# A change to a kernel

A Trainium2 kernel in raw Bass. Each change is traced through the code before it is run; then its result is given, and at the end why.

## The inputs

The reference program's inputs, by name, type and shape:

~~~text
L0_attn_hidden_states: float32 [4, 512, 512]
L0_attn_Wq: float32 [512, 2048]
L0_attn_Wk: float32 [512, 2048]
L0_attn_Wv: float32 [512, 2048]
L0_attn_Wo: float32 [2048, 512]
L0_attn_bo: float32 [512]
L0_ffn_gate_w: float32 [8, 512]
L0_ffn_gate_proj_w: float32 [8, 256, 512]
L0_ffn_up_proj_w: float32 [8, 256, 512]
L0_ffn_down_proj_w: float32 [8, 512, 256]
L0_c: float32 [4, 512]
L0_wmod: float32 [512, 3072]
L1_attn_W_in: float32 [1024, 512]
L1_attn_W_out: float32 [512, 1024]
L1_attn_A_theta: float32 [2, 512, 16]
L1_attn_B_real: float32 [2, 512, 16]
L1_attn_B_imag: float32 [2, 512, 16]
L1_attn_C_real: float32 [2, 512, 16]
L1_attn_C_imag: float32 [2, 512, 16]
L1_attn_norm_w: float32 [512]
L1_ffn_w_gate: float32 [512, 2048]
L1_ffn_w_up: float32 [512, 2048]
L1_ffn_w_down: float32 [2048, 512]
L1_c: float32 [4, 512]
L1_wmod: float32 [512, 3072]
~~~

## The kernel

This version passes the check below. Parts that the changes do not touch are left out, as marked.

~~~python
from contextlib import ExitStack
import concourse.bass as bass
from concourse import mybir
F32 = mybir.dt.float32
F32R = mybir.dt.float32r
BF16 = mybir.dt.bfloat16
I32 = mybir.dt.int32
U32 = mybir.dt.uint32
ALU = mybir.AluOpType
ACT = mybir.ActivationFunctionType
AX_X = mybir.AxisListType.X
P = 128
NB = 4
S = 512
H = 512
NT = S // P
NC = H // P
GA = 8
GE = 8
GD = 4
# ... lines 21 to 26 left out
HI, LO = 0, 1
# ... lines 28 to 34 left out
def layernorms(stage, g, b):
    nxt = {"A": 1, "B": 2}.get(stage)
    if stage == "C":
        return (2, b + 2) if b < 2 else (3, b - 2)
    if isinstance(g, int) and g == 0 and b < 2:
        return {"A": 0, "B": 1, "D": 3}[stage], b + 2
    if nxt and isinstance(g, int) and g == 7 and b >= 2:
        return nxt, b - 2
    return None
def ln_index(k, b):
    return k * NB + b
def routed(stage, g, b):
    if stage == "A" and isinstance(g, int) and g == GA - 1 and b == 3:
        return 0
    if stage == "B" and isinstance(g, int) and g == 0 and b < 3:
        return b + 1
    return None
def tail_of(stage, g, b):
    if b > 0:
        return (stage, g, b - 1) if stage != "C" else None
    if isinstance(g, int) and g == 0:
# ... lines 56 to 73 stand in the diff
                    n += 1
# ... lines 75 to 80 stand in the diff
    return g * (NB * NT) + (RING[("tail", stage, 1, b)] - NB * NT)
def ring_before(stage, g, b):
    tail = tail_of(stage, g, b)
    if tail is None:
        return None
    if isinstance(g, int):
        return RING[("tail", *tail)]
    if b > 0:
        return ring_at(stage, g, b - 1)
    return g * (NB * NT) + (RING[("tail", stage, 0, 3)] - NB * NT)
# ... lines 91 to 105 left out
def build(nc, x_in, wa, wbe, wdn, winout, coef, cT, wmod0, wmod1, gwT, bo, norm_w, out, rows_d):
    with ExitStack() as ctx:
# ... lines 108 to 112 left out
        hT = sb("hT", [P, 2, NC, NB * S], F32R)
        stage = sb("stage", [P, 2, 1024])
        tmp = sb("tmp", [P, 2, S])
# ... lines 116 to 139 left out
        def shared(makers):
            outs = []
            for maker in makers:
                with ExitStack() as part:
                    outs.append(maker(lambda name, shape, dt=F32: part.enter_context(
# ... lines 145 to 162 left out
        def over_d(a):
            return (a("hh", [P, 4, S]), a("mx", [P, S]), a("fl", [P, 6, S], BF16), a("ad", [P, 4, 2, S], F32R))
        ((wm, cin), (kt, vt, qt, ot, kvb, rr, bor), (sg, pr, ab, Wd, crow, sqj, ct),
         (hh, mx, fl, ad)) = shared([over_pro, over_a, over_b, over_d])
# ... lines 167 to 174 left out
        ab4 = xn
# ... lines 176 to 202 left out
        ring_full = sem("ring_full")
        ring_read = sem("ring_read")
        ring_done = sem("ring_done")
        ln_chain = sem("ln_chain")
        xn_ready = sem("xn_ready")
# ... lines 208 to 246 left out
        d_h = sem("d_h_done")
        d_abs = sem("d_abs_done")
        d_sp = sem("d_sparsify_chain")
# ... lines 250 to 253 left out
        NSP = 17
        @block.sync
        def _(sp):
# ... lines 257 to 265 left out
            def raw(n, j, src, size):
                if not (isinstance(n, int) and n < 2):
                    sp.wait_ge(split_done, n - 1)
                sp.dma_start(stage[:, j % 2, 0:size], src).then_inc(stage_full[j % 2], 16)
# ... lines 270 to 334 left out
            def store(b):
                sp.wait_ge(ring_done, RING[("tail", "D", GD - 1, b)] + NT)
# ... lines 337 to 344 left out
        def _(pe):
            def mm3(o, lhs, rhs, start, stop, **kw):
                pe.matmul(o, lhs(HI), rhs(HI), start=start, stop=False, **kw)
                pe.matmul(o, lhs(HI), rhs(LO), start=False, stop=False, **kw)
                return pe.matmul(o, lhs(LO), rhs(HI), start=False, stop=stop, **kw)
            def hcol(c, b, t):
                return lambda s: hT[:, s, c, b * S + t * P:b * S + (t + 1) * P]
            def hrow(c, b):
                return lambda s: hT[:, s, c, b * S:(b + 1) * S]
            def ring_slot(n, par):
                if not (isinstance(n, int) and n < 2):
                    pe.wait_ge(ring_read, n - 1)
                return TAIL[par]
# ... lines 358 to 373 stand in the diff
                pe.wait_ge(gw_ready, 1)
                o = ring_slot(n, n % 2)
                for t in range(NT):
                    for c in range(NC):
                        last = mm3(o[:, t * 8:(t + 1) * 8], hcol(c, b, t), lambda s, c=c: gw[:, s, c, :],
# ... lines 379 to 387 stand in the diff
            def pro():
                pe.wait_ge(silu_c, 1)
                cols, rows = COL_KIND, ROW_PART
                for n in range(12):
# ... lines 392 to 394 left out
                    if kind in cols:
                        k, sc = 2 * layer + cols[kind] // 2, cols[kind] % 2
                        o = bank[0 if k == 0 else 1]
                        for m in range(NC):
                            at = ((k % 4) * 2 + sc) * 16 + m * NB
                            for c in range(NC):
                                last = pe.matmul(o[:, at:at + NB], w[:, c, m * P:(m + 1) * P],
                                                 scT[:, layer, c, :], start=c == 0, stop=c == NC - 1)
                        last.then_inc(col_full, 1)
                    if (layer, kind) in rows:
# ... lines 405 to 407 left out
                        for c in range(NC):
                            last = pe.matmul(bank[6 + i % 2][0:NB, :], scT[:, layer, c, :], w[:, c, :],
# ... lines 410 to 417 stand in the diff
                if b == 0:
                    pe.wait_ge(split_done, g * NSA + 4)
                for t in range(NT):
                    o = ring_slot(n0 + t, par_of("A", g, b, t))
# ... lines 422 to 424 left out
                    last.then_inc(ring_full, 1)
            def tails(stage_, g, b):
                tail = tail_of(stage_, g, b)
                if tail is None:
                    return
                n0 = ring_before(stage_, g, b)
                {"A": tail_a, "B": tail_b, "D": tail_d}[tail[0]](tail[1], tail[2], n0)
            def step_a(g, b):
                s = g * NB + b
                first = isinstance(g, int) and g == 0
                if first:
# ... lines 436 to 440 left out
                def accumulate(t):
                    pe.wait_ge(pj_lo, s * 6 + (t + 1))
                    if t == 0 and not (first and b == 0):
# ... lines 444 to 450 left out
                for t in range(NT):
                    if not (first and b == 0 and t < 2):
# ... lines 453 to 461 left out
                for pair in range(2):
                    pe.wait_ge(pj_lo, s * 6 + (3 + pair))
                    for c in range(NC):
                        last = mm3(bank[pair][:, :], lambda h, c=c: wq[:, h, c, pair * P:(pair + 1) * P],
                                   hrow(c, b), c == 0, c == NC - 1)
# ... lines 467 to 473 stand in the diff
                    for pair in range(2):
                        mm3(bank[banks[pair]][:, :], lambda h: kvb[:, h, pair, kind, :],
                            lambda h: qt[:, h, pair, :], True, True).then_inc(nn_full, 1)
                extras("A", g, b)
            def tail_b(e, b, n0):
# ... lines 479 to 482 left out
                for t in range(NT):
                    o = ring_slot(n0 + t, par_of("B", e, b, t))
# ... lines 485 to 487 left out
                    last.then_inc(ring_full, 1)
            def step_b(e, b):
                s = e * NB + b
                first = isinstance(e, int) and e == 0
                if first:
                    need_h(1, b)
                for i in range(2):
                    if b == 0:
                        pe.wait_ge(split_done, e * NSB + (BASE_B + i + 1))
                    if first and b == 0:
# ... lines 498 to 501 left out
                    for u, o, full in ((0, bank[i], bg_full), (1, bank[4 + i], bu_full)):
                        for c in range(NC):
# ... lines 504 to 510 stand in the diff
                        half, ic = n // 8, n % 8
                        pe.wait_ge(m_scaled, n + 1)
# ... lines 513 to 516 left out
                        for j in range(2):
                            m = 2 * half + j
# ... lines 519 to 521 left out
            def step_c(b):
# ... lines 523 to 526 left out
                tails("C", 0, b)
                for t in range(NT):
                    n = NT * b + t
                    if n >= 6:
                        pe.wait_ge(y_read, n - 5)
                    for c in range(NC):
# ... lines 533 to 539 stand in the diff
                if b == 0:
                    pe.wait_ge(split_done, g * NSD + (BASE_D + 6))
                for t in range(NT):
                    o = ring_slot(n0 + t, par_of("D", g, b, t))
# ... lines 544 to 546 left out
                    last.then_inc(ring_full, 1)
            def step_d(g, b):
                s = g * NB + b
                first = isinstance(g, int) and g == 0
                if first:
                    need_h(3, b)
                if first and b == 0:
                    pe.wait_ge(y_read, NT * NB)
                for r in range(4):
                    if b == 0:
                        pe.wait_ge(split_done, g * NSD + (BASE_D + r + 1))
                    if not (first and b == 0 and r < 2):
                        pe.wait_ge(d_h, s * 4 + (r - 1))
                    for u, o, full in ((0, bank[r % 2], dg_full), (1, bank[4 + r % 2], du_full)):
                        for c in range(NC):
# ... lines 562 to 569 stand in the diff
        @block.scalar
        def _(act):
            def load_row(stage_, g, b):
                kind = {"A": R_GA0, "B": R_GB0, "D": R_GB1}[stage_]
                if stage_ == "A" and isinstance(g, int) and g == 0:
                    if b == 0:
                        act.wait_ge(rows_stored, 16)
                    if b >= 2:
                        act.wait_ge(ring_read, RING[("tail", "A", 0, b - 2)] + NT)
                elif isinstance(g, int) and g == 0 and b < 2:
                    prev = {"B": ("A", GA - 1), "D": ("B", GE - 1)}[stage_]
                    act.wait_ge(ring_read, RING[("tail", *prev, b + 2)] + NT)
                elif b >= 2:
                    act.wait_ge(ring_read, ring_at(stage_, g, b - 2) + NT)
                elif isinstance(g, int):
                    act.wait_ge(ring_read, RING[("tail", stage_, g - 1, b + 2)] + NT)
                else:
                    act.wait_ge(ring_read, g * (NB * NT) + (RING[("tail", stage_, 0, b + 2)] - NB * NT + NT))
                act.dma_start(row[:, b % 2, :], rows_d[kind, b, :].partition_broadcast(P)) \
                    .then_inc(row_full[b % 2], 16)
            def wsplit(count, j, dst, size):
                act.wait_ge(stage_full[j % 2], count)
                act.activation(dst, stage[:, j % 2, 0:size], ACT.Copy).then_inc(split_hi, 1)
# ... lines 593 to 595 left out
            def split_b(e, j):
                dst = (W2[:, 0:1024], W2[:, 2048:3072], Wd[:, HI, 0, :], Wd[:, HI, 1, :])[j]
                wsplit(e * 32 + (8 * BASE_B + 16 * (j // 2 + 1)), j, dst, (1024, 1024, 512, 512)[j])
            def split_d(g, j):
                w = (W1a, W1a, W1b, W1b)[j] if j < 4 else None
# ... lines 601 to 614 stand in the diff
                    act.activation(tmp[:, n % 2, :], TAIL[n % 2][:, :], ACT.Identity,
                                   scale=modc[:, k, 1, c, b:b + 1], bias=modc[:, k, 0, c, b:b + 1]) \
                        .then_inc(ring_read, 1)
                    act.wait_ge(ring_read, n + 1)
                    act.activation(hT[:, HI, c, b * S:(b + 1) * S], tmp[:, n % 2, :], ACT.Copy) \
                        .then_inc(h_hi, 1)
            def router(b):
# ... lines 622 to 630 stand in the diff
            def pro():
                for b in range(NB):
                    act.dma_start(x[:, b * NT:(b + 1) * NT, :], x_in[b].rearrange("(t p) n -> p t n", p=P)) \
                        .then_inc(x_in_s[b], 16)
                act.wait_ge(small_loaded, 32)
# ... lines 636 to 645 stand in the diff
                elif b > 0:
                    act.wait_ge(y_read, NT * b)
                act.dma_start(crow[:, which, :], rows_d[R_P1 + which, b, :].partition_broadcast(P)) \
                    .then_inc(crow_full[which], 16)
            def ln_c_rows(stage_, g, b):
                ln = layernorms(stage_, g, b)
                if ln and ln[0] == 2:
                    crows(0, ln[1])
                    crows(1, ln[1])
            def out_hi(s, pair):
                act.wait_ge(o_num, s * 2 + (pair - 1))
                act.activation(ot[:, HI, pair, :], bank[6 + pair][:, :], ACT.Copy).then_inc(o_hi, 1)
            def step_a(g, b):
                s = g * NB + b
                first = isinstance(g, int) and g == 0
                last = isinstance(g, int) and g == GA - 1
                load_row("A", g, b)
                for t in range(NT):
                    act.wait_ge(pj_full, s * 6 + (t + 1))
                    if not (first and b == 0 and t < 2):
                        act.wait_ge(kvmm, s * 4 + (t - 1))
                    act.activation(kt[:, t % 2, HI, :], bank[t % 2][:, 0:256], ACT.Relu)
                    act.activation(vt[:, t % 2, HI, :, 0:P],
# ... lines 669 to 673 left out
                if tail_of("A", g, b):
                    out_hi(s, 0)
                    out_hi(s, 1)
                for pair in range(2):
                    act.wait_ge(pj_full, s * 6 + (5 + pair))
# ... lines 679 to 684 stand in the diff
                kv = bank[4][:, 0:2 * VW].rearrange("p (a n) -> p a n", a=2)
                for lo in (0, HD):
                    q = slice(lo, lo + HD)
# ... lines 688 to 693 stand in the diff
                        split_b(0, 1)
                    else:
                        split_a(g + 1, 2)
                if b == 0 and not first:
                    act.wait_ge(ring_full, ring_before("A", g, b) + NT)
                    split_a(g, 3)
                extras("A", g, b)
            def step_b(e, b):
                s = e * NB + b
                first = isinstance(e, int) and e == 0
                load_row("B", e, b)
                if first and b == 0:
# ... lines 706 to 708 left out
                for i in range(2):
                    act.wait_ge(bg_full, s * 2 + (i + 1))
                    if not (first and b == 0):
                        act.wait_ge(b_p, s * 2 + (i - 1))
                    act.activation(sg[:, i, :], bank[i][:, :], ACT.Silu).then_inc(b_silu, 1)
# ... lines 714 to 719 stand in the diff
                    act.wait_ge(b_p, s * 2 + (i + 1))
                    act.activation(ab[:, HI, i, :], pr[:, i, :], ACT.Copy).then_inc(b_hi, 1)
# ... lines 722 to 728 stand in the diff
                        m = (b - 1) + j
                        act.wait_ge(m_used, 8 * (m // 2 + 1))
                        act.activation(M[:, HI, m, :], bank[6 + j][:, :], ACT.Copy).then_inc(m_hi, 1)
            def step_c(b):
                ln_c_rows("C", 0, b)
                crows(2, b)
                for t in range(NT):
# ... lines 736 to 738 left out
                        act.wait_ge(y_read, NT * b)
                    if n > 0:
# ... lines 741 to 755 stand in the diff
                    split_d(0, 3)
                for r in range(4):
                    act.wait_ge(dg_full, s * 4 + (r + 1))
                    if first and b == 0 and r == 0:
                        act.wait_ge(ring_done, RING[("tail", "B", GE - 1, 3)] + NT)
                    if not (first and b == 0):
                        act.wait_ge(d_lo, s * 4 + (r - 3))
                    act.activation(hh[:, r, :], bank[r % 2][:, :], ACT.Silu).then_inc(d_silu, 1)
# ... lines 764 to 780 stand in the diff
                    act.wait_ge(c_add, NT * NB)
                for r in range(4):
                    act.wait_ge(d_sp, s * NSP + (NSP - 3 + r))
                    act.activation(ad[:, r, HI, :], hh[:, r, :], ACT.Copy).then_inc(d_hi, 1)
# ... lines 785 to 789 left out
        def _(dve):
# ... lines 791 to 797 left out
            def take(n, par, after_act=False):
                if after_act:
                    dve.wait_ge(ring_read, n)
                dve.wait_ge(ring_full, n + 1)
                if not (isinstance(n, int) and n < 2):
                    dve.wait_ge(ring_done, n - 1)
# ... lines 804 to 807 left out
                    seq(dve.tensor_tensor(na[:, :], ve[:, :], rstd[:, :], ALU.mult), "ln")
# ... lines 809 to 812 left out
            def ln_stats(k, b, t):
                if t == 0:
                    if k == 0:
                        dve.wait_ge(x_in_s[b], 16)
                    elif k == 3:
                        dve.wait_ge(c_add, NT * (b + 1))
                    else:
                        prev = {1: ("A", GA - 1), 2: ("B", GE - 1)}[k]
# ... lines 821 to 832 stand in the diff
                    dve.wait_ge(pq_add, NT * NB)
                for t in range(NT):
                    last = dve.tensor_scalar(xn[:, t, :], x[:, b * NT + t, :], mv[:, t, 0:1], rstd[:, t:t + 1],
                                             ALU.subtract, ALU.mult)
# ... lines 837 to 843 stand in the diff
                        dve.tensor_tensor(xn[:, t, :], xn[:, t, :], crow[:, 0, :], ALU.mult).then_inc(pq_mul, 1)
# ... lines 845 to 847 left out
            def router(b):
                n = RING[("rt", b)]
                take(n, n % 2, True)
                dve.tensor_copy(tmp[:, n % 2, 0:NT * 8], TAIL[n % 2][:, 0:NT * 8]).then_inc(ring_read, 1)
                dve.wait_ge(ring_done, n + 1)
# ... lines 853 to 872 left out
            def late(stage_, g, b):
                ln = layernorms(stage_, g, b)
                if ln:
                    ln_gated(*ln)
                rt = routed(stage_, g, b)
                if rt is not None:
                    router(rt)
            def pro():
# ... lines 881 to 887 left out
                seq(dve.tensor_tensor(cin[:, 1, :, :], cin[:, 1, :, :], cin[:, 2, :, :], ALU.subtract), "p")
# ... lines 889 to 894 stand in the diff
                    src = bank[0 if k == 0 else 1][:, (k * 2 + sc) * 16:(k * 2 + sc + 1) * 16] \
# ... lines 896 to 933 left out
                dve.memset(vt[:, :, HI, :, P:VW].bitcast(F32), 1.0)
# ... lines 935 to 947 stand in the diff
                    return
                n0 = ring_before(stage_, g, b) if stage_ != "end" else RING[("tail", "D", GD - 1, 3)]
                ts, tg, tb = tail
                key = RING[("tail", ts, tg if isinstance(tg, int) else 1, tb)]
                par = (key + t) % 2
                if t == 0:
                    rn0 = {"A": 0, "B": NB * GA, "D": NB * (GA + GE)}[ts]
                    dve.wait_ge(row_full[tb % 2], tg * 32 + (8 * rn0 + 16 * (tb // 2 + 1)))
                take(n0 + t, par, t == 0)
                if ts == "B":
                    dve.scalar_tensor_tensor(out=tmp[:, par, :], in0=TAIL[par][:, :],
                                             scalar=rwe[:, tb * NT + t:tb * NT + t + 1], in1=row[:, tb % 2, :],
                                             op0=ALU.mult, op1=ALU.mult).then_inc(ring_read, 1)
                elif ts == "A" and isinstance(tg, int) and tg == GA - 1:
                    if t == 0 and tb == 0:
                        dve.wait_ge(bo_loaded, 16)
                    link(dve.tensor_tensor(tmp[:, par, :], TAIL[par][:, :], bor[:, :], ALU.add),
                         bo_add, tb * NT + t + 1)
                    dve.tensor_tensor(tmp[:, par, :], tmp[:, par, :], row[:, tb % 2, :], ALU.mult) \
                        .then_inc(ring_read, 1)
                else:
                    dve.tensor_tensor(tmp[:, par, :], TAIL[par][:, :], row[:, tb % 2, :], ALU.mult) \
                        .then_inc(ring_read, 1)
# ... lines 971 to 978 left out
            def out_lo(s, pair):
                dve.wait_ge(o_hi, s * 2 + (pair - 1))
                dve.tensor_tensor(ot[:, LO, pair, :], bank[6 + pair][:, :],
# ... lines 982 to 987 stand in the diff
                                             in1=kt[:, t % 2, HI, :].bitcast(F32), op0=ALU.max, op1=ALU.subtract)
                    dve.tensor_tensor(vt[:, t % 2, LO, :, 0:P],
                                      bank[t % 2][:, 256:512].rearrange("p (a n) -> p a n", a=2),
                                      vt[:, t % 2, HI, :, 0:P].bitcast(F32), ALU.subtract).then_inc(pj_lo, 1)
                    if tail_of("A", g, b):
                        if t == 0:
# ... lines 994 to 1003 stand in the diff
                                             in1=qt[:, HI, pair, :].bitcast(F32), op0=ALU.max,
# ... lines 1005 to 1007 left out
                for lo in (0, HD):
                    q = slice(lo, lo + HD)
                    dve.tensor_tensor(kvb[q, LO, :, 0, q], kv[q, :, q], kvb[q, HI, :, 0, q].bitcast(F32),
                                      ALU.subtract)
                    last = dve.tensor_tensor(kvb[q, LO, :, 1, q], kv[q, :, P:P + 1].to_broadcast([HD, 2, HD]),
                                             kvb[q, HI, :, 1, q].bitcast(F32), ALU.subtract)
                last.then_inc(kvb_lo, 1)
                for t in range(NT):
                    tail_evac("A", g, b, t)
                for pair in range(2):
                    dve.wait_ge(nn_full, s * 4 + (pair + 1))
                    if tail_of("A", g, b):
# ... lines 1020 to 1026 left out
                late("A", g, b)
            def split_b(e, i):
# ... lines 1029 to 1031 left out
                dve.tensor_tensor(W2[:, i * 2048 + 1024:(i + 1) * 2048], stage[:, i, :],
                                  W2[:, i * 2048:i * 2048 + 1024].bitcast(F32), ALU.subtract) \
                    .then_inc(split_done, 1)
            def step_b(e, b):
                s = e * NB + b
                if isinstance(e, int) and e == 0 and b == 0:
                    invert(NB * GA, 1)
# ... lines 1039 to 1044 stand in the diff
                    if not (isinstance(e, int) and e == 0 and b == 0):
                        dve.wait_ge(b_lo, s * 2 + (i - 1))
# ... lines 1047 to 1054 stand in the diff
                    for n in range(4 * b, 4 * b + 4):
                        dve.wait_ge(m_loaded[n % 4], 16 * (n // 4 + 1))
                        dve.tensor_scalar(mstage[:, n % 4, 512:1024], mstage[:, n % 4, 512:1024],
                                          kcoef[:, n % 8:n % 8 + 1], None, ALU.mult).then_inc(m_scaled, 1)
                if b == 0:
                    if not (isinstance(e, int) and e == 0):
                        dve.wait_ge(ring_read, ring_before("B", e, b) + NT)
                        link(dve.tensor_copy(rwe[:, :], rw[:, :, bass.ds(e, 1)].rearrange("p t a -> p (t a)")),
                             rwe_done, e)
                for i in range(2):
                    dve.wait_ge(b_hi, s * 2 + (i + 1))
                    dve.tensor_tensor(ab[:, LO, i, :], pr[:, i, :], ab[:, HI, i, :].bitcast(F32),
                                      ALU.subtract).then_inc(b_lo, 1)
                late("B", e, b)
                if isinstance(e, int) and e == 0:
                    seq(dve.tensor_copy(rwe[:, b * NT:(b + 1) * NT], rw[:, b * NT:(b + 1) * NT, 0]), "rt")
                    if b in (1, 3):
                        for j in range(2):
                            m = (b - 1) + j
                            dve.wait_ge(m_hi, m + 1)
                            dve.tensor_tensor(M[:, LO, m, :], bank[6 + j][:, :], M[:, HI, m, :].bitcast(F32),
                                              ALU.subtract).then_inc(m_lo, 1)
            def step_c(b):
# ... lines 1078 to 1085 stand in the diff
                inv_sqrt()
                dve.wait_ge(crow_full[2], 16 * (b + 1))
# ... lines 1088 to 1092 left out
                                             scalar=rstd[:, t:t + 1], in1=crow[:, 2, :], op0=ALU.mult,
                                             op1=ALU.mult).then_inc(y_read, 1)
# ... lines 1095 to 1105 stand in the diff
                    ins.then_inc(d_sp, 1)
                def after(k):
                    dve.wait_ge(d_sp, s * NSP + k)
# ... lines 1109 to 1134 stand in the diff
                op(tt(ft, fs, c01, ALU.add))
# ... lines 1136 to 1150 stand in the diff
                    tail_evac("end", GD - 1, 3, t)
            walk(dve, pro, step_a, step_b, step_c, step_d, epi)
        @block.gpsimd
        def _(pool):
            def lo_part(dst, src, hi):
                return pool.tensor_tensor(dst, src, hi.bitcast(F32), ALU.subtract)
            def wsplit(n, j, lo, hi, size):
# ... lines 1158 to 1160 left out
                lo_part(lo, stage[:, j % 2, 0:size], hi).then_inc(split_done, 1)
            def split_a(g, j):
                w, at = ((W1a, 0), (W1a, 1024), (W1b, 0), (W1b, 2048))[j]
                off = (2048, 2048, 1024, 1024)[j]
                wsplit(g * NSA + j, j, w[:, at + off:at + off + 1024], w[:, at:at + 1024], 1024)
            def split_b(e, j):
                n = e * NSB + (BASE_B + j)
                wsplit(n, j, Wd[:, LO, j - 2, :], Wd[:, HI, j - 2, :], 512)
            def split_d(g, j):
                n = g * NSD + (BASE_D + j)
                if j < 4:
                    w, at = (W1a, W1a, W1b, W1b)[j], (j % 2) * 2048
                    wsplit(n, j, w[:, at + 1024:at + 2048], w[:, at:at + 1024], 1024)
# ... lines 1174 to 1194 stand in the diff
                    pool.wait_ge(ring_read, n + 1)
                    pool.tensor_copy(lg[:, :, :], tmp[:, n % 2, 0:NT * 8].rearrange("p (t e) -> p t e", t=NT)) \
                        .then_inc(ring_done, 1)
            def add_tail(tail, n0):
                ts, tg, tb = tail
                key = RING[("tail", ts, tg if isinstance(tg, int) else 1, tb)]
                for t in range(NT):
                    pool.wait_ge(ring_read, n0 + t + 1)
                    xt = x[:, tb * NT + t, :]
                    pool.tensor_tensor(xt, xt, tmp[:, (key + t) % 2, :], ALU.add).then_inc(ring_done, 1)
            def tails(stage_, g, b):
                tail = tail_of(stage_, g, b)
                if tail:
                    add_tail(tail, ring_before(stage_, g, b))
            def pro():
# ... lines 1210 to 1216 left out
                pool.tensor_copy(gw[:, HI, :, :], gwr[:, :, :]).then_inc(gw_hi_s, 1)
                pool.wait_ge(gw_hi_s, 1)
# ... lines 1219 to 1244 stand in the diff
                    n = NT * b + t
# ... lines 1246 to 1252 stand in the diff
                    split_d(0, 2)
                    split_d(0, 3)
                if b == 3 and not (isinstance(g, int) and g == GD - 1):
# ... lines 1256 to 1264 stand in the diff
                if b == 0:
                    split_d(g, 4)
                    split_d(g, 5)
            def epi():
                add_tail(("D", GD - 1, 3), RING[("tail", "D", GD - 1, 3)])
# ... lines 1270 to 1311 left out
~~~

## The check

Each version is built for the chip and then run in the instruction-level simulator with its race detector on. The run must end, and the outputs must be finite and agree with the reference within bounds. A version can fail by a data race, a semaphore race, a deadlock, NaN or inf, wrong values, a read of memory that it has not written, or a refusal by the build. The simulator fills memory that was never written with NaN and refuses most reads of bytes that still belong to an earlier tile.

## Change 1, to the kernel above

~~~diff
--- before.py
+++ after.py
@@ -56,18 +56,19 @@
         return {"A": None, "B": ("A", GA - 1, 3), "C": ("B", GE - 1, 3), "D": None}[stage]
     return stage, g - 1, 3
 def plan_ring():
-    at, n = {("ln", 0, 0): 0, ("ln", 0, 1): NT}, 2 * NT
+    at, n = {("ln", 0, 0, 0): 0, ("ln", 0, 0, 1): 2, ("ln", 0, 1, 0): 4, ("ln", 0, 1, 1): 6}, 8
     for stage, groups in (("A", GA), ("B", GE), ("C", 1), ("D", GD)):
         for g in range(groups):
             for b in range(NB):
-                tail = tail_of(stage, g, b)
-                if tail:
-                    at[("tail", *tail)] = n
-                    n += NT
-                ln = layernorms(stage, g, b)
+                tail, ln = tail_of(stage, g, b), layernorms(stage, g, b)
+                parts = [("tail", *tail)] if tail else []
                 if ln:
-                    at[("ln", *ln)] = n
-                    n += NC
+                    halves = [("ln", *ln, 0), ("ln", *ln, 1)]
+                    parts = {"A": halves[:1] + parts + halves[1:], "B": halves[:1] + parts + halves[1:],
+                             "C": parts + halves, "D": halves + parts}[stage]
+                for part in parts:
+                    at[part] = n
+                    n += NT if part[0] == "tail" else NC // 2
                 rt = routed(stage, g, b)
                 if rt is not None:
                     at[("rt", rt)] = n
@@ -75,6 +76,8 @@
     at[("tail", "D", GD - 1, 3)] = n
     return at
 RING = plan_ring()
+def ln_end(k, b):
+    return RING[("ln", k, b, 1)] + NC // 2
 def ring_at(stage, g, b):
     if isinstance(g, int):
         return RING[("tail", stage, g, b)]
@@ -358,16 +361,20 @@
             def par_of(stage, g, b, t):
                 base = RING[("tail", stage, g if isinstance(g, int) else 1, b)]
                 return (base + t) % 2
-            def ln_transposes(k, b):
-                n0 = RING[("ln", k, b)]
-                pe.wait_ge(xn_ready, ln_index(k, b) + 1)
-                for c in range(NC):
-                    o = ring_slot(n0 + c, (n0 + c) % 2)
+            def ln_transposes(ln, half):
+                if ln is None:
+                    return
+                k, b = ln
+                if half == 0:
+                    pe.wait_ge(xn_ready, ln_index(k, b) + 1)
+                for i in range(2):
+                    n, c = RING[("ln", k, b, half)] + i, 2 * half + i
+                    o = ring_slot(n, n % 2)
                     for t in range(NT):
                         last = pe.transpose(o[:, t * P:(t + 1) * P], xn[:, t, c * P:(c + 1) * P], ident[:, :])
                     last.then_inc(ring_full, 1)
             def need_h(k, b):
-                pe.wait_ge(ring_done, RING[("ln", k, b)] + NC)
+                pe.wait_ge(ring_done, ln_end(k, b))
             def router(b):
                 n = RING[("rt", b)]
                 need_h(1, b)
@@ -379,9 +386,6 @@
                                    c == 0, c == NC - 1)
                 last.then_inc(ring_full, 1)
             def extras(stage_, g, b):
-                ln = layernorms(stage_, g, b)
-                if ln:
-                    ln_transposes(*ln)
                 rt = routed(stage_, g, b)
                 if rt is not None:
                     router(rt)
@@ -410,8 +414,9 @@
                                              start=c == 0, stop=c == NC - 1)
                         last.then_inc(rowp_full, 1)
                 pe.wait_ge(const_ready, 1)
-                ln_transposes(0, 0)
-                ln_transposes(0, 1)
+                for b in range(2):
+                    ln_transposes((0, b), 0)
+                    ln_transposes((0, b), 1)
             def tail_a(g, b, n0):
                 s = g * NB + b
                 pe.wait_ge(o_lo, s * 2 + 2)
@@ -467,7 +472,10 @@
                     last.then_inc(pj_full, 1)
                     if pair == 0:
                         accumulate(NT - 1)
+                ln = layernorms("A", g, b)
+                ln_transposes(ln, 0)
                 tails("A", g, b)
+                ln_transposes(ln, 1)
                 pe.wait_ge(pj_lo, s * 6 + 6)
                 pe.wait_ge(kvb_lo, s + 1)
                 for kind, banks in ((1, (5, 4)), (0, (6, 7))):
@@ -504,7 +512,10 @@
                             last = mm3(o[:, :], lambda h, c=c: gu[:, i, h, u, c, :], hrow(c, b),
                                        c == 0, c == NC - 1)
                         last.then_inc(full, 1)
+                ln = layernorms("B", e, b)
+                ln_transposes(ln, 0)
                 tails("B", e, b)
+                ln_transposes(ln, 1)
                 extras("B", e, b)
                 if first:
                     for n in range(4 * b, 4 * b + 4):
@@ -533,7 +544,8 @@
                         last = mm3(bank[YB[n % 6]][:, :], hcol(c, b, t), lambda h, c=c: M[:, h, c, :],
                                    c == 0, c == NC - 1)
                     last.then_inc(y_full, 1)
-                extras("C", 0, b)
+                    if t >= 2:
+                        ln_transposes(layernorms("C", 0, b), t - 2)
             def tail_d(g, b, n0):
                 s = g * NB + b
                 pe.wait_ge(d_lo, s * 4 + 4)
@@ -562,8 +574,12 @@
                             last = mm3(o[:, :], lambda h, c=c: gud[r // 2][:, r % 2, h, u, c, :], hrow(c, b),
                                        c == 0, c == NC - 1)
                         last.then_inc(full, 1)
+                    if b == 0 and r in (1, 2):
+                        ln_transposes(layernorms("D", g, b), r - 1)
+                if b > 0:
+                    ln_transposes(layernorms("D", g, b), 0)
+                    ln_transposes(layernorms("D", g, b), 1)
                 tails("D", g, b)
-                extras("D", g, b)
             def epi():
                 tail_d(GD - 1, 3, RING[("tail", "D", GD - 1, 3)])
             walk(pe, pro, step_a, step_b, step_c, step_d, epi)
@@ -601,14 +617,17 @@
                 dst = w[:, (j % 2) * 2048:(j % 2) * 2048 + 1024] if j < 4 else \
                     W2[:, (j - 4) * 1024:(j - 3) * 1024]
                 wsplit(g * 48 + (8 * BASE_D + 16 * (j // 2 + 1)), j, dst, 1024)
-            def ln_out(k, b):
-                n0 = RING[("ln", k, b)]
+            def ln_out(ln, half):
+                if ln is None:
+                    return
+                k, b = ln
+                n0 = RING[("ln", k, b, half)]
                 if k < 2:
                     act.wait_ge(col_done, (2, 8)[k])
                 if n0 > 0:
                     act.wait_ge(ring_read, n0)
-                for c in range(NC):
-                    n = n0 + c
+                for i in range(2):
+                    n, c = n0 + i, 2 * half + i
                     act.wait_ge(ring_full, n + 1)
                     if n >= 2:
                         act.wait_ge(ring_done, n - 1)
@@ -622,9 +641,6 @@
                 act.wait_ge(rt_sub, b + 1)
                 act.activation(pe8[:, :, :], lg[:, :, :], ACT.Exp).then_inc(rt_exp, 1)
             def extras(stage_, g, b):
-                ln = layernorms(stage_, g, b)
-                if ln:
-                    ln_out(*ln)
                 rt = routed(stage_, g, b)
                 if rt is not None:
                     router(rt)
@@ -636,10 +652,12 @@
                 act.activation(scT[:, :, :, :], cTs[:, :, :, :], ACT.Silu).then_inc(silu_c, 1)
                 for j in range(2):
                     split_a(0, j)
-                ln_out(0, 0)
+                ln_out((0, 0), 0)
+                ln_out((0, 0), 1)
                 split_a(0, 2)
                 split_a(0, 3)
-                ln_out(0, 1)
+                ln_out((0, 1), 0)
+                ln_out((0, 1), 1)
             def crows(which, b):
                 if b > 0 and which < 2:
                     act.wait_ge(pq_sum, NT * b)
@@ -679,6 +697,8 @@
                     if pair == 0 and not (first and b == 0):
                         act.wait_ge(nn_full, s * 4)
                     act.activation(qt[:, HI, pair, :], bank[pair][:, :], ACT.Relu).then_inc(pj_hi, 1)
+                ln = layernorms("A", g, b)
+                ln_out(ln, 0)
                 act.wait_ge(kvmm, s * 4 + 4)
                 if first and b == 0:
                     act.wait_ge(aconst, 1)
@@ -688,6 +708,7 @@
                     act.activation(kvb[q, HI, :, 0, q], kv[q, :, q], ACT.Copy)
                     ins = act.activation(kvb[q, HI, :, 1, q], kv[q, :, P:P + 1].to_broadcast([HD, 2, HD]), ACT.Copy)
                 ins.then_inc(kvb_hi, 1)
+                ln_out(ln, 1)
                 if b == 3:
                     if last:
                         split_b(0, 0)
@@ -714,6 +735,9 @@
                     if b == 3 and not (isinstance(e, int) and e == GE - 1):
                         act.wait_ge(bu_full, s * 2 + (i + 1))
                         split_b(e + 1, i)
+                ln_c_rows("B", e, b)
+                ln = layernorms("B", e, b)
+                ln_out(ln, 0)
                 if tail_of("B", e, b):
                     act.wait_ge(ring_full, ring_before("B", e, b) + NT)
                 for i in range(2):
@@ -722,7 +746,7 @@
                 if b == 0:
                     split_b(e, 2)
                     split_b(e, 3)
-                ln_c_rows("B", e, b)
+                ln_out(ln, 1)
                 extras("B", e, b)
                 if first and b in (1, 3):
                     for j in range(2):
@@ -741,15 +765,25 @@
                         act.wait_ge(y_sq, n)
                     act.activation(sqj[:, :], bank[YB[n % 6]][:, :], ACT.Square,
                                    accum_out=ssum[:, t:t + 1]).then_inc(y_sq, 1)
+                ln_out(layernorms("C", 0, b), 0)
+                ln_out(layernorms("C", 0, b), 1)
                 if b < 2:
                     if b == 0:
                         act.wait_ge(m_lo, 4)
                     split_d(0, b)
-                extras("C", 0, b)
             def step_d(g, b):
                 s = g * NB + b
                 first = isinstance(g, int) and g == 0
+                ln = layernorms("D", g, b)
                 load_row("D", g, b)
+                def absolute(r):
+                    act.wait_ge(d_h, s * 4 + (r + 1))
+                    if r == 0:
+                        if ln:
+                            act.wait_ge(ring_full, ln_end(*ln))
+                        if not (first and b == 0):
+                            act.wait_ge(d_sp, s * NSP)
+                    act.activation(ab4[:, r, :], hh[:, r, :], ACT.Abs).then_inc(d_abs, 1)
                 if first and b == 0:
                     act.wait_ge(y_full, NT * NB)
                     split_d(0, 2)
@@ -764,17 +798,15 @@
                     if b == 3 and not (isinstance(g, int) and g == GD - 1):
                         act.wait_ge(du_full, s * 4 + (r + 1))
                         split_d(g + 1, r)
-                ln = layernorms("D", g, b)
-                if ln:
-                    ln_out(*ln)
-                for r in range(4):
-                    if r == 0:
-                        act.wait_ge(d_h, s * 4 + 4)
-                        if ln:
-                            act.wait_ge(ring_full, RING[("ln", *ln)] + NC)
-                        if not (first and b == 0):
-                            act.wait_ge(d_sp, s * NSP)
-                    act.activation(ab4[:, r, :], hh[:, r, :], ACT.Abs).then_inc(d_abs, 1)
+                    if b == 0 and r in (1, 2):
+                        ln_out(ln, r - 1)
+                    if not ln and r > 0:
+                        absolute(r - 1)
+                if ln and b > 0:
+                    ln_out(ln, 0)
+                    ln_out(ln, 1)
+                for r in range(4) if ln else (3,):
+                    absolute(r)
                 if tail_of("D", g, b):
                     act.wait_ge(ring_full, ring_before("D", g, b) + NT)
                 if first and b == 0:
@@ -821,12 +853,13 @@
                         dve.wait_ge(ring_done, RING[("tail", *prev, b)] + NT)
                 seq(dve.bn_stats(st6[:, t, :], x[:, b * NT + t, :]), "ln")
                 seq(dve.bn_aggr(mv[:, t, :], st6[:, t, :]), "ln")
-            def ln_apply(k, b):
+            def ln_rstd():
                 seq(dve.tensor_scalar(ve[:, :], mv[:, :, 1], EPS, None, ALU.add), "ln")
                 inv_sqrt()
+            def ln_apply(k, b):
                 n = ln_index(k, b)
                 if n > 0:
-                    dve.wait_ge(ring_full, RING[("ln", (n - 1) // NB, (n - 1) % NB)] + NC)
+                    dve.wait_ge(ring_full, ln_end((n - 1) // NB, (n - 1) % NB))
                 if k == 2 and b > 0:
                     dve.wait_ge(pq_add, NT * b)
                 if k == 3 and b == 0:
@@ -837,7 +870,7 @@
                 last.then_inc(xn_ready, 1)
             def ln_gated(k, b):
                 if k == 2:
-                    dve.wait_ge(ring_full, RING[("ln", k, b)] + NC)
+                    dve.wait_ge(ring_full, ln_end(k, b))
                     dve.wait_ge(crow_full[0], 16 * (b + 1))
                     dve.wait_ge(crow_full[1], 16 * (b + 1))
                     for t in range(NT):
@@ -889,6 +922,7 @@
                 seq(dve.tensor_reduce(kcoef[:, :], cin[:, 1, :, :], AX_X, ALU.add), "p")
                 for t in range(NT):
                     ln_stats(0, 0, t)
+                ln_rstd()
                 ln_apply(0, 0)
                 def columns(n, k, sc):
                     dve.wait_ge(col_full, n)
@@ -935,13 +969,14 @@
                 dve.memset(vt[:, :, LO, :, P:VW].bitcast(F32), 0.0).then_inc(aconst, 1)
                 for t in range(NT):
                     ln_stats(0, 1, t)
+                ln_rstd()
                 ln_apply(0, 1)
-            def early(stage_, g, b, t):
-                ln = layernorms(stage_, g, b)
+            def stats(ln, tiles):
                 if ln:
-                    ln_stats(*ln, t)
-                    if t == NT - 1:
-                        ln_apply(*ln)
+                    for t in tiles:
+                        ln_stats(*ln, t)
+                    if NT - 1 in tiles:
+                        ln_rstd()
             def tail_evac(stage_, g, b, t):
                 tail = tail_of(stage_, g, b) if stage_ != "end" else ("D", GD - 1, 3)
                 if tail is None:
@@ -982,6 +1017,7 @@
                                   ot[:, HI, pair, :].bitcast(F32), ALU.subtract).then_inc(o_lo, 1)
             def step_a(g, b):
                 s = g * NB + b
+                ln = layernorms("A", g, b)
                 for t in range(NT):
                     dve.wait_ge(pj_hi, s * 6 + (t + 1))
                     dve.scalar_tensor_tensor(out=kt[:, t % 2, LO, :], in0=bank[t % 2][:, 0:256], scalar=0.0,
@@ -994,10 +1030,13 @@
                             invert(s, 1)
                         if t >= 2:
                             normalise(s, t % 2)
-                    early("A", g, b, t)
+                    if t in (1, 2):
+                        stats(ln, (2 * t - 2, 2 * t - 1))
                 if tail_of("A", g, b):
                     out_lo(s, 0)
                     out_lo(s, 1)
+                if ln:
+                    ln_apply(*ln)
                 for pair in range(2):
                     dve.wait_ge(pj_hi, s * 6 + (5 + pair))
                     dve.scalar_tensor_tensor(out=qt[:, LO, pair, :], in0=bank[pair][:, :], scalar=0.0,
@@ -1039,6 +1078,8 @@
                     for part in (normalise, out_lo):
                         for pair in range(2):
                             part(NB * GA, pair)
+                ln = layernorms("B", e, b)
+                stats(ln, range(NT))
                 for i in range(2):
                     dve.wait_ge(bu_full, s * 2 + (i + 1))
                     dve.wait_ge(b_silu, s * 2 + (i + 1))
@@ -1047,8 +1088,8 @@
                     dve.tensor_tensor(pr[:, i, :], sg[:, i, :], bank[4 + i][:, :], ALU.mult).then_inc(b_p, 1)
                     if b == 3 and not (isinstance(e, int) and e == GE - 1):
                         split_b(e + 1, i)
-                    early("B", e, b, 2 * i)
-                    early("B", e, b, 2 * i + 1)
+                    if ln and i == 0:
+                        ln_apply(*ln)
                 for t in range(NT):
                     tail_evac("B", e, b, t)
                 if isinstance(e, int) and e == 0:
@@ -1078,8 +1119,7 @@
                 for t in range(NT):
                     tail_evac("C", 0, b, t)
                 ln = layernorms("C", 0, b)
-                for t in range(NT):
-                    ln_stats(*ln, t)
+                stats(ln, range(NT))
                 ln_apply(*ln)
                 dve.wait_ge(y_sq, NT * (b + 1))
                 seq(dve.tensor_scalar(ve[:, :], ssum[:, :], 1.0 / H, EPS_RMS, ALU.mult, ALU.add), "ln")
@@ -1095,11 +1135,18 @@
                 ln_gated(*ln)
             def step_d(g, b):
                 s = g * NB + b
+                ln = layernorms("D", g, b)
+                if ln and b == 0:
+                    stats(ln, range(NT))
+                    ln_apply(*ln)
                 for r in range(4):
                     dve.wait_ge(du_full, s * 4 + (r + 1))
                     dve.wait_ge(d_silu, s * 4 + (r + 1))
                     dve.tensor_tensor(hh[:, r, :], hh[:, r, :], bank[4 + r % 2][:, :], ALU.mult).then_inc(d_h, 1)
-                    early("D", g, b, r)
+                    if ln and b > 0 and r == 1:
+                        stats(ln, range(NT))
+                    if ln and b > 0 and r == 2:
+                        ln_apply(*ln)
                 done = [0]
                 def op(ins):
                     done[0] += 1
@@ -1109,26 +1156,22 @@
                 c01, c23, fa, fb, fs, ft = (fl[:, i, :] for i in range(6))
                 a = [ab4[:, r, :] for r in range(4)]
                 tt = dve.tensor_tensor
-                if layernorms("D", g, b):
-                    for t in range(NT):
-                        tail_evac("D", g, b, t)
-                    late("D", g, b)
-                dve.wait_ge(d_abs, s * 4 + 4)
+                dve.wait_ge(d_abs, s * 4 + 2)
                 op(tt(c01, a[0], a[1], ALU.is_ge))
                 op(tt(mx[:, :], a[0], a[1], ALU.max))
+                tail_evac("D", g, b, 0)
                 op(tt(a[0], a[0], a[1], ALU.min))
+                dve.wait_ge(d_abs, s * 4 + 4)
                 op(tt(c23, a[2], a[3], ALU.is_ge))
-                if not layernorms("D", g, b):
-                    tail_evac("D", g, b, 0)
                 after(4)
                 op(tt(a[1], a[2], a[3], ALU.max))
+                tail_evac("D", g, b, 1)
                 op(tt(a[2], a[2], a[3], ALU.min))
                 after(5)
                 op(tt(fb, a[0], a[1], ALU.is_ge))
                 after(6)
                 op(tt(fa, mx[:, :], a[2], ALU.is_ge))
-                if not layernorms("D", g, b):
-                    tail_evac("D", g, b, 1)
+                tail_evac("D", g, b, 2)
                 after(8)
                 op(tt(fs, fa, fb, ALU.add))
                 after(9)
@@ -1136,15 +1179,12 @@
                 op(tt(fa, fs, c01, ALU.subtract))
                 op(tt(fb, fs, c23, ALU.subtract))
                 op(tt(fs, fs, c23, ALU.add))
-                if not layernorms("D", g, b):
-                    tail_evac("D", g, b, 2)
+                tail_evac("D", g, b, 3)
                 for r, (flag, bound, cmp) in enumerate(((ft, 2.0, ALU.is_ge), (fa, 1.0, ALU.is_ge),
                                                         (fb, 0.0, ALU.is_le), (fs, 1.0, ALU.is_le))):
                     after(10 + r)
                     op(dve.scalar_tensor_tensor(out=hh[:, r, :], in0=flag, scalar=bound, in1=hh[:, r, :],
                                                 op0=cmp, op1=ALU.mult))
-                if not layernorms("D", g, b):
-                    tail_evac("D", g, b, 3)
                 assert done[0] == NSP
             def epi():
                 for t in range(NT):
@@ -1174,21 +1214,21 @@
                 else:
                     at = (j - 4) * 1024
                     wsplit(n, j, W2[:, 2048 + at:2048 + at + 1024], W2[:, at:at + 1024], 1024)
-            def ln_out(k, b):
-                n0 = RING[("ln", k, b)]
-                for c in range(NC):
+            def ln_out(ln, half):
+                if ln is None:
+                    return
+                k, b = ln
+                for i in range(2):
+                    n, c = RING[("ln", k, b, half)] + i, 2 * half + i
                     pool.wait_ge(h_hi, ln_index(k, b) * NC + c + 1)
                     hs = slice(b * S, (b + 1) * S)
-                    lo_part(hT[:, LO, c, hs], tmp[:, (n0 + c) % 2, :], hT[:, HI, c, hs]).then_inc(ring_done, 1)
-                if k == 2:
+                    lo_part(hT[:, LO, c, hs], tmp[:, n % 2, :], hT[:, HI, c, hs]).then_inc(ring_done, 1)
+                if k == 2 and half == 1:
                     for t in range(NT):
                         pool.wait_ge(pq_sum, NT * b + t + 1)
                         xt = x[:, b * NT + t, :]
                         pool.tensor_tensor(xt, xt, xn[:, t, :], ALU.add).then_inc(pq_add, 1)
             def extras(stage_, g, b):
-                ln = layernorms(stage_, g, b)
-                if ln:
-                    ln_out(*ln)
                 rt = routed(stage_, g, b)
                 if rt is not None:
                     n = RING[("rt", rt)]
@@ -1219,26 +1259,37 @@
                 lo_part(gw[:, LO, :, :], gwr[:, :, :], gw[:, HI, :, :]).then_inc(gw_ready, 1)
                 split_a(0, 0)
                 split_a(0, 1)
-                ln_out(0, 0)
+                ln_out((0, 0), 0)
+                ln_out((0, 0), 1)
                 split_a(0, 2)
                 split_a(0, 3)
-                ln_out(0, 1)
+                ln_out((0, 1), 0)
+                ln_out((0, 1), 1)
             def step_a(g, b):
                 if b == 3 and not (isinstance(g, int) and g == GA - 1):
                     for j in range(3):
                         split_a(g + 1, j)
+                ln = layernorms("A", g, b)
+                ln_out(ln, 0)
                 tails("A", g, b)
                 if b == 0 and not (isinstance(g, int) and g == 0):
                     split_a(g, 3)
+                ln_out(ln, 1)
                 extras("A", g, b)
             def step_b(e, b):
+                ln = layernorms("B", e, b)
+                ln_out(ln, 0)
                 tails("B", e, b)
                 if b == 0:
                     split_b(e, 2)
                     split_b(e, 3)
+                ln_out(ln, 1)
                 extras("B", e, b)
             def step_c(b):
                 tails("C", 0, b)
+                ln = layernorms("C", 0, b)
+                ln_out(ln, 0)
+                ln_out(ln, 1)
                 if b < 2:
                     split_d(0, b)
                 for t in range(NT):
@@ -1246,7 +1297,6 @@
                     pool.wait_ge(y_read, n + 1)
                     xt = x[:, NT * b + t, :]
                     pool.tensor_tensor(xt, xt, ct[:, n % 2, :], ALU.add).then_inc(c_add, 1)
-                extras("C", 0, b)
             def step_d(g, b):
                 s = g * NB + b
                 if isinstance(g, int) and g == 0 and b == 0:
@@ -1256,9 +1306,9 @@
                     for j in range(4):
                         split_d(g + 1, j)
                 ln = layernorms("D", g, b)
+                ln_out(ln, 0)
+                ln_out(ln, 1)
                 tails("D", g, b)
-                if ln:
-                    ln_out(*ln)
                 for r in range(4):
                     pool.wait_ge(d_hi, s * 4 + (r + 1))
                     lo_part(ad[:, r, LO, :], hh[:, r, :], ad[:, r, HI, :]).then_inc(d_lo, 1)
~~~

### Trace

1. The hunks in order.
 - `plan_ring`: each layernorm ring entry ("ln",k,b) becomes two halves of 2 slots, ordered per stage: A and B half0, tail, half1; C tail, half0, half1; D half0, half1, tail. `ln_end` is added.
 - PE: `ln_transposes(ln, half)`, `need_h`, and call sites in pro, A, B, C (inside the t loop), D (inside the r loop when b == 0).
 - ACT: `ln_out(ln, half)`, moved in A, B, C, D; `ln_c_rows` moved in B; a new `absolute(r)`.
 - DVE: `ln_rstd` split from `ln_apply`; `stats`; A, B, D reordered; `tail_evac` in D placed among the sparsify ops, with a split wait on d_abs.
 - Pool: `ln_out` by halves, moved in A, B, C, D.

2. Ring numbers. The prologue gives 0,2,4,6, n = 8. Old: 0, 4, then 8. A g=0 b=0: tail None, ln (0,2), so halves at 8 and 10. b=1: tail (A,0,0), ln (0,3): half0 12, tail 14..17, half1 18, end 20. All parts have even length, so parity of every part after the first is even until a router slot (1 long) enters. Each tail still takes NT = 4 and each ln 4, so group totals are unchanged. The dynamic formulas use `RING[("tail",stage,0,3)] - NB*NT`; `ring_at` uses tail at g=1.

3. Does `ring_before` still give the tail's start? It returns `RING[("tail",*tail)]` for integer g. For symbolic g there is no ln, so `g*16 + RING[tail A 0 3] - 16`. Tail (A,0,3) is placed at g=1,b=0, before b=1. In g=1 no ln exists, so the value matches. D: A's g=7 b=2,3 carry ln (1,0),(1,1) and are integers. Tail (A,7,1) stands after half0 of ln (1,0), and its ring entry is explicit. The next `ring_before` is by entry as well. This holds.

4. PE order against ring order. A: `ln_transposes(ln,0)`, `tails`, `ln_transposes(ln,1)`, then `extras` router. B the same. C: `tails("C",0,b)` first, halves at t=2,3. D: halves then `tails`. For D b=0: r=1,2, then tails after. Each agrees with the plan. ACT and Pool: A pool half0, tails, half1; B the same; C tails, halves; D halves, tails. DVE does the tails between; ring_full waits are by count.

5. Cross-engine signals on the ring. ring_read is incremented by ACT (ln) and DVE (tails, routers), ring_full by PE, ring_done by Pool alone. ACT's half1 waits `ring_read >= n0`, so all DVE tail reads precede it. DVE after ACT: `take(n0+t, par, t == 0)` waits `ring_read >= n` at t=0. For two writers of ring_read to be ordered, each hand-over needs this; both exist. In `ln_out`, n0 = 0 skips; half1 at n0 = 2 waits ring_read ≥ 2, already ACT's own.

6. Stage A cycle check at g=0,b=1. ACT: `ln_out(ln,0)` after the qt Relu, needs ring_full 13, from PE half0 after both q pairs, which needs xn_ready. DVE: stats at t=1,2, out_lo twice, `ln_apply`, then qt LO. `out_lo` needs o_hi from ACT, issued before the q Relu: `out_hi(s, 0)`, fine. PE q projections for pairs 0 and 1 need pj_lo s*6+3 and +4, which are t values before. `ln_apply` waits `ring_full >= ln_end(previous)`: earlier. DVE does not need ACT's ln. ACT's `ln_out(ln,0)` needs `tmp` slot reuse `ring_done >= n-1`, Pool's previous. PE `ring_slot` waits ring_read n-1. PE `tails` needs o_lo: done. Tail slot 14: ring_read ≥ 13 from ACT half0. DVE tail_evac sits after kvb_lo, which needs kvb_hi: ACT issues it before half1. PE half1 slot 18 needs ring_read 17, slot 19 needs 18: tail read by DVE. ACT half1 waits ring_read 18, fine. Then PE waits pj_lo and kvb_lo: DVE gave them before the tail. No cycle.

7. Does `x` feed the stats in time? A g=7, b=2: ln (1,0): waits `ring_done >= RING[tail A 7 0]+NT`. Tail (A,7,0) is in the ring at A 7 b=1, complete before. b=3: ln (1,1), tail (A,7,1) in b=2 between half0 and half1 there. B e=0,b=0: ln (1,2): tail (A,7,2) at A 7 b=3. b=1: ln (1,3), tail (A,7,3) at B 0 b=0. Pool's done arrives on its own.

8. Stage B, b=0, e=0. DVE stats come before the i loop; `ln_apply` after i=0. Its mv and rstd: normalise and invert use other buffers as far as printed; `inv_sqrt` scratch is DVE-owned, and the lines are left out. rstd is written in `ln_rstd` and read in `ln_apply`. In A, `ln_rstd` runs at t=2, and `ln_apply` after t=3's normalise and out_lo; `invert` at t=0. Whether normalise touches rstd lies on left-out lines.

9. In-order reads of rstd: inv_sqrt ends through `seq`, so the apply sees it. xn overwrite: `ln_apply` waits that PE finished transposes of n-1. In stage B e=7, ln_gated for k=2 multiplies xn after ln_end; the next apply waits pq_add NT*b. pq_add from Pool at half1. In stage B, DVE `late("B")` waits ring_full ln_end(2,0): PE half1 after tails, tails read by DVE earlier. crow: ACT `ln_c_rows("B")` still precedes `ln_out`; crows wait pq_sum NT*b, for b=1 from the prior step's `ln_gated`, which needs only ring_full and crow from other engines. Fine.

10. Stage C. PE halves occur at t=2,3, before y of t=3 is full. y slots: `n >= 6: y_read n-5`. PE at C b=0, t=2 waits xn_ready for (2,2): DVE tail_evac, stats, `ln_apply` (k=2, wait pq_add 8), before y_sq. Half1 at t=3: slot n waits ring_read n-1 from ACT `ln_out`. ACT's `ln_out` follows four Squares, which need y_full of t=3. PE order at t=3: matmuls, y_full, then half1. So y_full reaches 4 before the half1 wait. Half0's two slots need ring_read of the tail, by DVE. For b=1: n=6, t=2 needs y_read 1; fine. n=7 needs 2. For b=2: n=8..11 need y_read 3..6; all in earlier steps. b=2 has ln (3,0), stats wait c_add NT*1: Pool step_c(0), fine. `ln_apply` k=3,b=0 waits pq_add 16, Pool C b=1 half1; pq_sum from ln_gated(2,3) in C b=1. Fine. ACT `ln_out` in C b=0 now precedes `split_d(0,0)`, Pool alike.

11. `tails("C")` for b=0: tail (B,7,3), needs row and PE data already present. c_add in Pool after half1 needs y_read by DVE: DVE waits y_sq before its y_read and ln_gated after. ACT's Squares for the next b wait y_read earlier. Pool's pq_add needs pq_sum from `ln_gated`, which DVE issues after y_read writes; those write ct[:, n%2] and need c_add!

12. That is the sharp place. Pool step_c order: tails, `ln_out` halves, and with k == 2 and half == 1 a wait `pq_sum >= NT*b+t+1`, then the `c_add` loop. DVE step_c order: tails, stats, `ln_apply`, y_sq wait, the y loop ending `.then_inc(y_read, 1)`, then `ln_gated(*ln)`, which raises pq_sum. Destination ct has two parts: Pool reads `ct[:, n % 2, :]`. With n=2, DVE must not overwrite ct[0] until c_add 1. Pool in C b=0 (ln (2,2)) stops at pq_sum ≥ 9, which only `ln_gated(2,2)` raises, after all four y writes. If the loop waits c_add for n≥2, DVE stalls at n=2, Pool stalls at pq_sum: a cycle. If it does not wait, ct[0] is overwritten unread. Before the change `extras("C",0,b)` stood after the c_add loop, so Pool met y_read first.

13. Does anything else break the ring? The y loop lines 1088 to 1092 are left out, but two ct slots and four tiles per step force one of the two outcomes. Only Pool increments c_add in the printed code. Pool being blocked, c_add stays 0 through C b=0. The earlier ln_gated(2,1) gave pq_sum 8 only.

14. Stage D briefly. Absolute(r) waits d_h; with ln it follows half1. DVE waits d_abs 2, and `tail_evac` 0 needs PE tails, after the r loop. ab4 is xn, guarded by ring_full ln_end. For b=0 half transposes at r=1,2 need xn_ready, which DVE applies before its r loop. No stop is visible there.

15. Forecast: step 12 is met on every schedule, at the first step of stage C. A correct kernel guarding a double-buffered ct has a c_add wait, so Pool and DVE wait on each other; a data race on ct is the alternative if the unseen wait is absent.

Verdict before the run: it deadlocks (chance of passing: 4 in 100).

### Result

The version deadlocked.

~~~text
DeadlockException: Deadlock detected!
simulate(): machine quiescent with 11 timeline(s) still parked — deadlock:
  Core 0: DVE waits for PL, PL waits for DVE.
  The program has branches, so an instruction said to be still to come may never run.
  Core 0: DVE is stuck at I-10323 (TensorScalarPtr, kernel.py:1132): c_x_added (Sem177) is 0 and must be >= 1. PL I-11995 (TensorTensor, kernel.py:1299) would add 1, but comes 6 instructions after I-11984, where PL is stuck; 15 more instructions would add to it.
  Core 0: PL is stuck at I-11984 (TensorTensor, kernel.py:1230): pq_sum (Sem141) is 8 and must be >= 9. DVE I-10334 (TensorTensor, kernel.py:880) would add 1, but comes 7 instructions after I-10323, where DVE is stuck; 7 more instructions would add to it.
  Core 0: PE is stuck at I-4072 (EventSemaphore, just before kernel.py:374): xn_ready (Sem138) is 11 and must be >= 12. DVE I-10385 (TensorScalarPtr, kernel.py:868) would add 1, but comes 34 instructions after I-10323, where DVE is stuck; 4 more instructions would add to it.
  C
~~~

## Trying a fix

Step 12 found it: DVE waits for c_x_added (Sem177) to reach 1, Pool for pq_sum to go from 8 to 9. The `pq_add` loop must again follow the `c_add` loop in stage C; the split `ln_out` halves can stay early, and stage B keeps its order.

~~~diff
--- before.py
+++ after.py
@@ -1224,9 +1224,11 @@
                     hs = slice(b * S, (b + 1) * S)
                     lo_part(hT[:, LO, c, hs], tmp[:, n % 2, :], hT[:, HI, c, hs]).then_inc(ring_done, 1)
-                if k == 2 and half == 1:
-                    for t in range(NT):
-                        pool.wait_ge(pq_sum, NT * b + t + 1)
-                        xt = x[:, b * NT + t, :]
-                        pool.tensor_tensor(xt, xt, xn[:, t, :], ALU.add).then_inc(pq_add, 1)
+                if k == 2 and b < 2 and half == 1:
+                    add_gated(b)
+            def add_gated(b):
+                for t in range(NT):
+                    pool.wait_ge(pq_sum, NT * b + t + 1)
+                    xt = x[:, b * NT + t, :]
+                    pool.tensor_tensor(xt, xt, xn[:, t, :], ALU.add).then_inc(pq_add, 1)
             def extras(stage_, g, b):
                 rt = routed(stage_, g, b)
@@ -1298,4 +1300,6 @@
                     xt = x[:, NT * b + t, :]
                     pool.tensor_tensor(xt, xt, ct[:, n % 2, :], ALU.add).then_inc(c_add, 1)
+                if b < 2:
+                    add_gated(b + 2)
             def step_d(g, b):
                 s = g * NB + b
~~~

Pool now answers every `y_read` with `c_add` before it waits for `pq_sum`, so DVE can finish its y loop and reach `ln_gated`. The count of `pq_add` stays 16: eight in stage B, eight in stage C, in the old order. The next `ln_apply` needs only increments from earlier steps. The remaining risk is the reordered stage D, which the failing run never reached and where another fault may hide; its printed waits appear to close. Chance of passing: 82 in 100.

The patched version passed the check.

The run confirms the cure in the simulator: stage C now ends, and the reordered stage D passes with it. The patched version was not run on a chip. The early halves of `ln_out` stay. Only the `pq_add` additions of stage C go back behind the `c_add` loop, where the kernel had them before the change. "every `y_read`" holds within one step of stage C.

## Why change 1 failed

The rule comes from the code and the message: two engines must not each wait for an increment that the other issues only after its own wait. A wait in one direction alone, such as DVE's on `c_add`, is allowed. Before the change the place of `extras("C", 0, b)` kept Pool to it.

A chip would hang too: the Trainium skill's page on debugging hangs lists an unsatisfiable set of semaphore waits as a cause, and its PSUM page calls these queues strict FIFO.

The trace in hindsight. The trace's forecast was right, and step 12 decided it.

Step 6 is false in "DVE does not need ACT's ln": `take(n0 + t, par, t == 0)` waits for `ring_read` 14 at the tail, which ACT's half0 supplies (slots 12 and 13), as step 5 says. No cycle follows.

Step 10 is false in "before y of t=3 is full" for half1: that call stands after `last.then_inc(y_full, 1)` at t=3, as the same step later states.

Steps 11 to 13 and 15 rested on the left-out y loop for DVE's `c_add` wait. The message settles it: the wait exists, so this is the deadlock, not the `ct` race. Step 8 left `normalise` and rstd open. The deadlock could not settle that; the patched version passed with that order unchanged, so the check finds no fault in it. The same pass bears out step 14 on stage D.

To carry over. When a helper is moved ahead of a loop on one engine, list every semaphore wait inside it. For each, check that the producing engine can reach the increment without needing the increments of that loop, especially through a double buffer.
